# A change to a kernel

A Trainium2 kernel in Tile for eight cores. Each change is traced through the code before it is run; then its result is given, and at the end why.

## The reference

~~~python
import numpy as np
import jax
import jax.numpy as jnp
def _softmax(x, axis=-1):
    return jax.nn.softmax(x, axis=axis)
def _gelu(x):
    return jax.nn.gelu(x, approximate=True)
def _silu(x):
    return jax.nn.silu(x)
def _sigmoid(x):
    return jax.nn.sigmoid(x)
def _layernorm(x, axis=-1, eps=1e-05):
    m = jnp.mean(x, axis=axis, keepdims=True)
    v = jnp.var(x, axis=axis, keepdims=True)
    return (x - m) / jnp.sqrt(v + eps)
def _scatter_add(tgt, idx, src, axis=0):
    return tgt.at[idx].add(src)
def _segment_sum(src, seg, n):
    return jax.ops.segment_sum(src, seg, n)
kernel_name = 'mk_cond_resid_d1_seqx_r4_ac04f9'
def setup_float32(seed: int=0):
    np.random.seed(seed)
    _w = jnp.asarray
    def _rec_inputs():
        import jax
        import jax.numpy as jnp
        _rk = jax.random.key(0)
        x = -0.0003929 + 0.9999 * jax.random.normal(jax.random.fold_in(_rk, 1), (32, 64, 1024), jnp.float32)
        _lenS = 64 - jax.random.randint(jax.random.fold_in(_rk, 7), (32,), 0, max(1, 64 // 4) + 1, jnp.int32)
        _lenS2 = 64 - jax.random.randint(jax.random.fold_in(_rk, 8), (32,), 0, max(1, 64 // 4) + 1, jnp.int32)
        cond_512 = 0.00782532 + 1.00527 * jax.random.normal(jax.random.fold_in(_rk, 11), (32, 128), jnp.float32)
        return (x, cond_512)
    x, cond_512 = _rec_inputs()
    def _L0_cond_setup():
        import jax, jax.numpy as jnp
        from jax import lax
        import numpy as np
        CIN, COUT, K, STYLE_DIM = (64, 64, 3, 128)
        N_LAYERS = 4
        TYPES = ('same', 'upsample', 'same', 'downsample')
        SCALE = 1.0 / float(np.sqrt(CIN * K ** 2))
        EPS = 1e-08
        _BK = np.array([1.0, 3.0, 3.0, 1.0], dtype=np.float32)
        BLUR_K = _BK / _BK.sum()
        def _blur(x, kern, pad):
            B, C, _ = x.shape
            xp = jnp.pad(x, ((0, 0), (0, 0), (pad[0], pad[1])))
            w = jnp.broadcast_to(kern.astype(x.dtype)[None, None, :], (C, 1, kern.shape[0]))
            return lax.conv_general_dilated(xp, w, (1,), 'VALID', feature_group_count=C, dimension_numbers=('NCH', 'OIH', 'NCH'))
        def _conv_same(x, w):
            p = (K - 1) // 2
            return lax.conv_general_dilated(x[None], w, (1,), [(p, p)], dimension_numbers=('NCH', 'OIH', 'NCH'))[0]
        def _conv_down(x, w):
            return lax.conv_general_dilated(x[None], w, (2,), 'VALID', dimension_numbers=('NCH', 'OIH', 'NCH'))[0]
        def _conv_up(x, w_t):
            return lax.conv_transpose(x[None], w_t, (2,), 'VALID', dimension_numbers=('NCH', 'IOH', 'NCH'), transpose_kernel=True)[0]
        def _layer(x, style, w, b, mw, mb, typ):
            s = style @ mw.T + mb
            weight = SCALE * w * s[:, None, :, None]
            demod = lax.rsqrt(jnp.sum(weight * weight, axis=(2, 3)) + EPS)
            weight = weight * demod[:, :, None, None]
            blur_k = jnp.asarray(BLUR_K)
            if typ == 'same':
                out = jax.vmap(_conv_same)(x, weight) + b[None, :, None]
            elif typ == 'upsample':
                out = jax.vmap(_conv_up)(x, weight.transpose(0, 2, 1, 3)) + b[None, :, None]
                out = _blur(out, 2.0 * blur_k, (1, 1))
            elif typ == 'downsample':
                xb = _blur(x, blur_k, (2, 2))
                out = jax.vmap(_conv_down)(xb, weight) + b[None, :, None]
            else:
                raise NotImplementedError(typ)
            return out
        key = jax.random.key(0)
        ks = jax.random.split(key, 6)
        B, L = (16, 1024)
        return {'x': jax.random.normal(ks[0], (B, CIN, L), dtype=jnp.float32), 'style': jax.random.normal(ks[1], (B, STYLE_DIM), dtype=jnp.float32), 'weights': jax.random.normal(ks[2], (N_LAYERS, COUT, CIN, K), dtype=jnp.float32), 'biases': jax.random.normal(ks[3], (N_LAYERS, COUT), dtype=jnp.float32) * 0.1, 'mod_w': jax.random.normal(ks[4], (N_LAYERS, CIN, STYLE_DIM), dtype=jnp.float32) / np.sqrt(STYLE_DIM), 'mod_b': 1.0 + 0.1 * jax.random.normal(ks[5], (N_LAYERS, CIN), dtype=jnp.float32)}
    _L0_cond_all = _L0_cond_setup()
    _L0_cond_in = {k: v for k, v in _L0_cond_all.items() if k in ('weights', 'biases', 'mod_w', 'mod_b')}
    del _L0_cond_all
    return {'x': x, 'cond_512': cond_512, 'L0_cond_weights': _L0_cond_in['weights'], 'L0_cond_biases': _L0_cond_in['biases'], 'L0_cond_mod_w': _L0_cond_in['mod_w'], 'L0_cond_mod_b': _L0_cond_in['mod_b']}
def reference_float32(x, cond_512, L0_cond_weights, L0_cond_biases, L0_cond_mod_w, L0_cond_mod_b):
    import jax
    import jax.numpy as jnp
    def _L0_cond_ref(x, style, weights, biases, mod_w, mod_b):
        import jax, jax.numpy as jnp
        from jax import lax
        import numpy as np
        CIN, COUT, K, STYLE_DIM = (64, 64, 3, 128)
        N_LAYERS = 4
        TYPES = ('same', 'upsample', 'same', 'downsample')
        SCALE = 1.0 / float(np.sqrt(CIN * K ** 2))
        EPS = 1e-08
        _BK = np.array([1.0, 3.0, 3.0, 1.0], dtype=np.float32)
        BLUR_K = _BK / _BK.sum()
        def _blur(x, kern, pad):
            B, C, _ = x.shape
            xp = jnp.pad(x, ((0, 0), (0, 0), (pad[0], pad[1])))
            w = jnp.broadcast_to(kern.astype(x.dtype)[None, None, :], (C, 1, kern.shape[0]))
            return lax.conv_general_dilated(xp, w, (1,), 'VALID', feature_group_count=C, dimension_numbers=('NCH', 'OIH', 'NCH'))
        def _conv_same(x, w):
            p = (K - 1) // 2
            return lax.conv_general_dilated(x[None], w, (1,), [(p, p)], dimension_numbers=('NCH', 'OIH', 'NCH'))[0]
        def _conv_down(x, w):
            return lax.conv_general_dilated(x[None], w, (2,), 'VALID', dimension_numbers=('NCH', 'OIH', 'NCH'))[0]
        def _conv_up(x, w_t):
            return lax.conv_transpose(x[None], w_t, (2,), 'VALID', dimension_numbers=('NCH', 'IOH', 'NCH'), transpose_kernel=True)[0]
        def _layer(x, style, w, b, mw, mb, typ):
            s = style @ mw.T + mb
            weight = SCALE * w * s[:, None, :, None]
            demod = lax.rsqrt(jnp.sum(weight * weight, axis=(2, 3)) + EPS)
            weight = weight * demod[:, :, None, None]
            blur_k = jnp.asarray(BLUR_K)
            if typ == 'same':
                out = jax.vmap(_conv_same)(x, weight) + b[None, :, None]
            elif typ == 'upsample':
                out = jax.vmap(_conv_up)(x, weight.transpose(0, 2, 1, 3)) + b[None, :, None]
                out = _blur(out, 2.0 * blur_k, (1, 1))
            elif typ == 'downsample':
                xb = _blur(x, blur_k, (2, 2))
                out = jax.vmap(_conv_down)(xb, weight) + b[None, :, None]
            else:
                raise NotImplementedError(typ)
            return out
        out = x
        for i, typ in enumerate(TYPES):
            out = _layer(out, style, weights[i], biases[i], mod_w[i], mod_b[i], typ)
        return out
    x = x + _L0_cond_ref(x, cond_512, L0_cond_weights, L0_cond_biases, L0_cond_mod_w, L0_cond_mod_b)
    return x
_drawn_inputs = setup_float32
def setup_float32(seed=0):
    import zlib
    import numpy as np
    out = dict(_drawn_inputs(seed))
    spreads = {}
    factors = {}
    for name, (base, spread) in spreads.items():
        noise = np.random.default_rng([zlib.crc32(name.encode()), seed]).standard_normal(out[name].shape)
        drawn = base * np.exp(spread * noise) if base else spread * noise
        out[name] = jnp.asarray(drawn.astype(out[name].dtype))
    for name, factor in factors.items():
        out[name] = (out[name] * factor).astype(out[name].dtype)
    return out
def setup_inputs():
    return {k: jnp.asarray(v).astype(jnp.bfloat16) for k, v in setup_float32(0).items()}
def reference(**inputs):
    out = reference_float32(**{k: v.astype(jnp.float32) for k, v in inputs.items()})
    return jax.tree.map(lambda v: v.astype(jnp.bfloat16), out)
~~~

## The kernel

This version passes the check below. Lines that stand in the diff are not repeated here, as marked.

~~~python
import concourse.bass as bass
from concourse import mybir
from concourse.libnrt import (
    PhysicalAddress,
    get_dma_mask_from_physical,
    logical_to_physical_core_id,
)
F32 = mybir.dt.float32
# ... lines 9 to 20 stand in the diff
def kernel(tc, ins, outs):
    nc = tc.nc
    x, style = ins["x"], ins["cond_512"]
    w, bias = ins["L0_cond_weights"], ins["L0_cond_biases"]
    mw, mb = ins["L0_cond_mod_w"], ins["L0_cond_mod_b"]
# ... lines 26 to 169 stand in the diff
                    for c in range(2):
                        pe.matmul(
# ... lines 172 to 326 stand in the diff
~~~

## The check

Each version is built for the chip and then run in the instruction-level simulator with its race detector on. The run must end, and the outputs must be finite and agree with the reference within bounds. A version can fail by a data race, a semaphore race, a deadlock, NaN or inf, wrong values, a read of memory that it has not written, or a refusal by the build. The simulator fills memory that was never written with NaN and refuses most reads of bytes that still belong to an earlier tile. Tile gives a tile its slot at its first write; tiles of one tag take their slots in the order in which the code first writes them, while other ready work may be reordered; a deadlock over slots is found when the kernel is built. The race detector takes semaphore waits and drains, with what follows from them, as order. Queue order serves between TensorE's matmuls and transposes, except in the row-tile case below; on another engine it does not order a compute instruction's write after an earlier compute instruction's read, whatever the distance. It also counts as data races, when nothing orders them, two engines on one PSUM bank and 32-partition quadrant, reads included; two matmuls from different row tiles of one tiling mode into one bank and quadrant; and two Pool instructions in which different Q7 cores both read or both write the same 16 partitions, the cores being counted from each operand's start partition. A wait on an engine's compute instruction covers its earlier compute instructions. Most reads of SBUF or PSUM bytes last written under another tensor's name are refused, padding included.

## Change 1, to the kernel above

~~~diff
--- before.py
+++ after.py
@@ -9,12 +9,14 @@
 BF16 = mybir.dt.bfloat16
 ACT = mybir.ActivationFunctionType
 OP = mybir.AluOpType
-POOL = mybir.EngineType.Pool
+E = mybir.EngineType
 L = 1024
-CH = 512
-NCH = L // CH
+PAD = 3
 EPS = 1e-8 * 64 * 9
 CK = [1.0, 6.0, 15.0, 20.0, 15.0, 6.0, 1.0]
+CHUNKS = [(256, 256, 1, 0), (512, 256, 1, 0), (0, 256, 2, 768)]
+PIECES = [(252, 516), (0, 252), (516, 1024)]
+GROUPS = [(1, 4), (4, 8)]
 def input_shard_spec():
     ax = ("core_a", "core_b", "hbm")
     return {"x": (ax, None, None), "cond_512": (ax, None)}
@@ -26,144 +28,173 @@
     out = outs[0]
     pe, dve, act, pool = nc.tensor, nc.vector, nc.scalar, nc.gpsimd
     H = (slice(0, 64), slice(64, 128))
-    pid = nc.sync.partition_id()
     with tc.sbuf_pool(name="sb", bufs=1) as sb, tc.psum_pool(name="ps", bufs=1) as ps:
-        big = [0]
-        def bank(shape):
-            big[0] += 1
-            return ps.tile(shape, F32, name=f"bk{big[0]}", tag="bank", bufs=7)
-        mw_sb = sb.tile([128, 2, 128], BF16, name="mw_sb")
-        w_sb = sb.tile([128, 4, 192], BF16, name="w_sb")
-        st_sb = sb.tile([4, 128], BF16, name="st_sb")
-        mbb_sb = sb.tile([8, 64], BF16, name="mbb_sb")
-        X = sb.tile([128, 2, L], BF16, name="X")
+        n_bank = [0]
+        def bank(shape, tag="bank", bufs=5):
+            n_bank[0] += 1
+            return ps.tile(shape, F32, name=f"bk{n_bank[0]}", tag=tag, bufs=bufs)
+        edge_bank = lambda shape: bank(shape, "edge", 2)
+        T = lambda shape, dt, name: sb.tile(shape, dt, name=name)
+        zero = T([128, 64], BF16, "zero")
+        STY = T([128, 128], BF16, "STY")
+        MB = T([128, 64], BF16, "MB")
+        BI = T([128, 64], BF16, "BI")
+        warm = T([128, 1], F32, "warm")
+        eps = T([128, 1], F32, "eps")
+        mw_sb = T([128, 2, 128], BF16, "mw_sb")
+        w_sb = T([128, 4, 192], BF16, "w_sb")
+        X = T([128, 2, L], BF16, "X")
+        ident = T([128, 128], BF16, "ident")
+        CI = T([64, 7, 64], BF16, "CI")
+        Y = T([128, 2, L + 2 * PAD], BF16, "Y")
+        Z = T([128, 2, 20], F32, "Z")
+        Y2 = T([128, 2, 16], BF16, "Y2")
+        Y3 = T([128, 2, 16], F32, "Y3")
+        csz = [wd * ns for _, wd, ns, _ in CHUNKS]
+        Rcv = [T([128, 7, 2, c], BF16, f"rcv{j}") for j, c in enumerate(csz)]
+        O = [T([128, 2, c], BF16, f"O{j}") for j, c in enumerate(csz)]
+        styT = T([128, 2, 2, 2], BF16, "styT")
+        sty8 = styT[:].rearrange("p h a t -> p (h a t)")
+        mwT = T([128, 4, 64], BF16, "mwT")
+        WT = T([128, 4, 3, 64], BF16, "WT")
+        SQ = T([64, 4, 3, 64], BF16, "SQ")
+        s2q = T([64, 4, 8], BF16, "s2q")
+        s16 = T([128, 4, 4], F32, "s16")
+        sq = T([128, 4, 8], F32, "sq")
+        d16 = T([128, 4, 8], F32, "d16")
+        mbT = T([128, 4], F32, "mbT")
+        W1s = T([128, 2, 3, 64], BF16, "W1s")
+        W4s = T([128, 3, 64], F32, "W4s")
+        B0 = T([128, 2, 3, 64], BF16, "B0")
+        V = T([128, 2, 5, 64], BF16, "V")
+        W2c = T([128, 9, 64], BF16, "W2c")
+        G = T([128, 2, 7, 64], BF16, "G")
+        e23 = T([128, 2], F32, "e23")
+        dd = T([128, 2], F32, "dd")
+        db = T([128, 2], F32, "db")
+        sc2 = T([128, 2, 2], F32, "sc2")
+        sv = T([64, 8], BF16, "sv")
+        v3 = T([64, 8], F32, "v3")
+        v3b = T([64, 8], BF16, "v3b")
+        bt = T([128, 2], F32, "bt")
+        btt = T([128, 2], F32, "btt")
+        XB = T([128, 2, L], F32, "XB")
+        XE = T([128, 2, 2, 2], F32, "XE")
+        XBe = T([128, 2, 2, 5], BF16, "XBe")
         wv = w[:, :, :, :].rearrange("l o c k -> o l (c k)")
         xv = x[:, :, :].rearrange("(t h) c l -> t (h c) l", h=2)
-        nc.sync.dma_start(out=mw_sb[:], in_=mw[:, :, :].rearrange("(a b) c s -> (b c) a s", b=2))
-        nc.scalar.dma_start(out=w_sb[0:64], in_=wv)
-        nc.gpsimd.dma_start(out=st_sb[:], in_=style[:, :])
-        nc.sync.dma_start(out=mbb_sb[0:4], in_=mb[:, :])
-        nc.scalar.dma_start(out=mbb_sb[4:8], in_=bias[:, :])
-        nc.sync.dma_start(out=X[:, 0], in_=xv[0])
-        nc.scalar.dma_start(out=X[:, 1], in_=xv[1])
-        nc.sync.dma_start(out=w_sb[64:128, 1:3], in_=wv[:, 1:3])
-        ident = sb.tile([128, 128], BF16, name="ident")
-        pool.memset(ident[:], 0.0)
-        pool.affine_select(
-            out=ident[:], in_=ident[:], compare_op=OP.not_equal, fill=1.0,
-            base=0, pattern=[[-1, 128]], channel_multiplier=1,
-        )
-        CI = sb.tile([64, 7, 64], BF16, name="CI")
-        for k in range(7):
-            dve.tensor_scalar(CI[:, k], ident[0:64, 0:64], CK[k] / 32.0, None, op0=OP.mult)
-        eps = sb.tile([128, 1], F32, name="eps")
-        dve.memset(eps[:], EPS)
-        warm = sb.tile([128, 1], F32, name="warm")
-        act.activation(warm[:], eps[:], ACT.Sqrt)
-        Rcv = [[sb.tile([128, 2, CH], BF16, name=f"rcv{j}_{s}") for s in range(7)] for j in range(NCH)]
-        O = [sb.tile([128, 2, CH], BF16, name=f"O{j}") for j in range(NCH)]
+        wk = lambda rows, l, k: w_sb[rows, l].rearrange("p (c k) -> p k c", k=3)[:, k]
+        flat = lambda ap: ap.rearrange("p a b c -> p (a b c)")
+        def bc(ap, n):
+            return ap.unsqueeze(2).to_broadcast([ap.shape[0], 2, n])
         with tc.collective(
-            replica_groups=[list(range(8))],
-            shared_outs=[r[:] for rj in Rcv for r in rj],
-            sems=7 * NCH,
-        ) as cc:
-            p_st = bank([128, 512])
-            stv = p_st[:, 0:8].rearrange("p (a h t) -> p a h t", a=2, h=2)
-            pe.matmul(stv[:, 0], st_sb[:], ident[0:4, 0:4], start=True, stop=True)
-            pe.matmul(stv[:, 1], st_sb[:], ident[0:4, 0:4].rearrange("p (t h) -> p h t", t=2), start=True, stop=True)
-            styT = sb.tile([128, 2, 2, 2], BF16, name="styT")
-            dve.tensor_copy(styT[:].rearrange("p h a t -> p a h t"), stv)
-            p_mb = bank([128, 512])
+            replica_groups=[list(range(8))], shared_outs=[r[:] for r in Rcv], sems=7 * len(CHUNKS)
+        ) as cc, tc.manual_schedule(engines={E.PE, E.DVE, E.Activation, E.Pool, E.SP}):
+            S = bank([128, 512], "small", 1)
+            psv = S[:, 0:32].rearrange("p (l n) -> p l n", l=4)
+            p_mb = S[:, 32:36]
+            p_st = S[:, 40:48].rearrange("p (a h t) -> p a h t", a=2, h=2)
+            pdv = S[:, 64:96].rearrange("p (l n) -> p l n", l=4)
+            p_b = S[:, 96:104]
+            p_b2 = S[:, 104:106]
             def mm2(dst, lhsT, rhs, **kw):
                 for c in range(2):
                     pe.matmul(dst[H[c]], lhsT, rhs, **kw)
-            mm2(p_mb[:, 0:8], (mbb_sb[:]), ident[0:8, 0:8], start=True, stop=True)
-            mbT = sb.tile([128, 8], F32, name="mbT")
-            dve.tensor_copy(mbT[:], p_mb[:, 0:8])
+            def fill(n, cols):
+                for _ in range(n):
+                    mm2(S[:, 256 : 256 + cols], zero[:], zero[:, 0:1].to_broadcast([128, cols]), start=True, stop=True)
+            dve.memset(zero[:], 0.0)
+            dve.memset(STY[:], 0.0)
+            dve.memset(eps[:], EPS)
+            dve.memset(MB[:], 0.0)
+            dve.memset(BI[:], 0.0)
+            nc.sync.dma_start(out=STY[0:4], in_=style[:, :])
+            nc.scalar.dma_start(
+                out=mw_sb[:], in_=mw[:, :, :].rearrange("l c s -> (l c) s").rearrange("(p a) s -> p a s", a=2)
+            )
+            act.activation(warm[:], zero[:, 0:1], ACT.Sqrt)
+            nc.sync.dma_start(out=w_sb[0:64], in_=wv)
+            nc.scalar.dma_start(out=X[:, 0], in_=xv[0])
+            nc.sync.dma_start(out=MB[0:4], in_=mb[:, :])
+            nc.scalar.dma_start(out=BI[0:4], in_=bias[:, :])
+            nc.sync.dma_start(out=X[:, 1], in_=xv[1])
+            pool.memset(ident[:], 0.0)
+            pool.affine_select(
+                out=ident[:], in_=ident[:], compare_op=OP.not_equal, fill=1.0,
+                base=0, pattern=[[-1, 128]], channel_multiplier=1,
+            )
+            nc.gpsimd.dma_start(out=w_sb[64:128, 1:3], in_=wv[:, 1:3])
+            for ap in (Z[:], Y2[:], Y3[:], Y[:, :, 0:PAD], Y[:, :, L + PAD :]):
+                pool.memset(ap, 0.0)
+            for k in range(7):
+                dve.tensor_scalar(CI[:, k], ident[0:64, 0:64], CK[k] / 32.0, None, op0=OP.mult)
+            fill(8, 256)
+            pe.matmul(p_st[:, 0], STY[:], ident[:, 0:4], start=True, stop=True)
+            pe.matmul(p_st[:, 1], STY[:], ident[:, 0:4].rearrange("p (t h) -> p h t", t=2), start=True, stop=True)
+            dve.tensor_copy(styT[:].rearrange("p h a t -> p a h t"), p_st)
             p_mw = bank([128, 2, 128])
             for a in range(2):
                 pe.matmul(p_mw[:, a], mw_sb[:, a], ident[:], start=True, stop=True)
-            mwT = sb.tile([128, 4, 64], BF16, name="mwT")
-            act.copy(mwT[:], p_mw[:].rearrange("p a (b c) -> p (a b) c", b=2))
-            wk = lambda rows, l, k: w_sb[rows, l].rearrange("p (c k) -> p k c", k=3)[:, k]
-            WT = sb.tile([128, 4, 3, 64], BF16, name="WT")
-            SQ = sb.tile([64, 4, 3, 64], BF16, name="SQ")
-            p_wt = {}
-            for lp in (2, 0):
-                p_wt[lp] = bank([128, 2, 3, 64])
-                for l in (lp, lp + 1):
-                    for k in range(3):
-                        mm2(p_wt[lp][:, l - lp, k], (wk(H[0], l, k)), ident[0:64, 0:64], start=True, stop=True)
-            p_s = bank([128, 4, 8])
+            mwv = mwT[:].rearrange("p l c -> p (l c)").rearrange("p (q a) -> p a q", a=2)
+            dve.tensor_copy(mwv[:, :, 64:128], p_mw[:, :, 64:128])
+            act.copy(mwv[:, :, 0:64], p_mw[:, :, 0:64])
+            p_w23 = bank([128, 2, 3, 64])
+            p_w01 = bank([128, 2, 3, 64])
+            p_wt = {0: p_w01[:, 0], 1: p_w01[:, 1], 2: p_w23[:, 0], 3: p_w23[:, 1]}
+            for l in (2, 3, 0, 1):
+                for k in range(3):
+                    mm2(p_wt[l][:, k], wk(H[0], l, k), ident[0:64, 0:64], start=True, stop=True)
+            act.activation(SQ[:, 2], p_wt[2][0:64], ACT.Square)
+            dve.tensor_copy(WT[:, 3], p_wt[3])
             for l in range(4):
-                mm2(p_s[:, l], (mwT[:, l]), styT[:].rearrange("p h a t -> p (h a t)"), start=True, stop=True)
-            for lp in (2, 0):
-                act.activation(SQ[:, lp : lp + 2], p_wt[lp][0:64], ACT.Square)
-                dve.tensor_copy(WT[:, lp : lp + 2], p_wt[lp][:])
-            s_all = sb.tile([128, 4, 8], F32, name="s_all")
-            dve.tensor_tensor(s_all[:], p_s[:], mbT[:, 0:4].unsqueeze(2).to_broadcast([128, 4, 8]), op=OP.add)
-            s2q = sb.tile([64, 4, 8], BF16, name="s2q")
-            dve.tensor_tensor(s2q[:], s_all[0:64], s_all[0:64], op=OP.mult)
-            s16 = sb.tile([128, 4, 4], F32, name="s16")
-            for h in range(2):
-                pool.tensor_copy(s16[H[h]], s_all[H[h], :, 4 * h : 4 * h + 4])
-            p_d = bank([128, 4, 8])
-            for l in (2, 1, 0, 3):
-                for k in range(3):
-                    mm2(p_d[:, l], (SQ[:, l, k]), s2q[:, l], start=(k == 0), stop=(k == 2))
-            sq = sb.tile([128, 4, 8], F32, name="sq")
-            act.activation(sq[:], p_d[:], ACT.Sqrt, bias=eps[:])
-            d_all = sb.tile([128, 4, 8], F32, name="d_all")
-            dve.reciprocal(d_all[:], sq[:])
-            d16 = sb.tile([128, 4, 4], F32, name="d16")
-            for h in range(2):
-                dve.tensor_copy(d16[H[h]], d_all[H[h], :, 4 * h : 4 * h + 4])
-            W2c = sb.tile([128, 9, 64], BF16, name="W2c")
-            pA = bank([128, 5, 64])
-            pB = bank([128, 4, 64])
+                mm2(psv[:, l], MB[:], ident[:, l : l + 1].to_broadcast([128, 8]), start=True, stop=False, skip_group_check=True)
+            for l in (2, 3, 0, 1):
+                kw = dict(start=False, stop=True, skip_group_check=True)
+                pe.matmul(psv[H[0], l], mwT[:, l], sty8, **kw)
+                pe.matmul(psv[H[1], l, 0:4], mwT[:, l], sty8[:, 4:8], **kw)
+            act.activation(s2q[:], psv[0:64], ACT.Square)
+            dve.tensor_copy(s16[:], psv[:, :, 0:4])
+            act.activation(SQ[:, 0:2], p_w01[0:64], ACT.Square)
+            pool.tensor_scalar(W4s[:], WT[:, 3], s16[:, 3, 1:2], None, op0=OP.mult)
+            pool.tensor_tensor(e23[:], s16[:, 2, 2:4], s16[:, 1, 2:4], op=OP.mult)
+            pool.tensor_tensor(SQ[:, 3], WT[0:64, 3], WT[0:64, 3], op=OP.mult)
+            for t in range(2):
+                act.activation(W1s[:, t], p_wt[0], ACT.Copy, scale=s16[:, 0, 2 + t : 3 + t])
+            pA = edge_bank([128, 5, 64])
+            pB = edge_bank([128, 4, 64])
             first = {0: True, 1: True}
-            for t in (2, 0, 1):
+            def blur_w(t):
                 for par in (0, 1):
                     Ks = list(range(par, 7, 2))
                     u0 = Ks[0] - t
                     up = u0 % 2
                     pos = (u0 + 2) // 2 if up == 0 else (u0 + 1) // 2
-                    dst = (pA if up == 0 else pB)[:, pos : pos + len(Ks)]
                     mm2(
-                        dst, (wk(H[0], 1, t)), CI[:, par:7:2], start=first[up], stop=(t == 1), skip_group_check=True
+                        (pA if up == 0 else pB)[:, pos : pos + len(Ks)], wk(H[0], 1, t), CI[:, par:7:2],
+                        start=first[up], stop=(t == 1), skip_group_check=True,
                     )
                     first[up] = False
+            def demod(l):
+                for k in range(3):
+                    kw = dict(start=(k == 0), stop=(k == 2), skip_group_check=True)
+                    pe.matmul(pdv[H[0], l], SQ[:, l, k], s2q[:, l], **kw)
+                    pe.matmul(pdv[H[1], l, 0:4], SQ[:, l, k], s2q[:, l, 4:8], **kw)
+            def rsqrt(rows, l, cols):
+                act.activation(sq[rows, l, cols], pdv[rows, l, cols], ACT.Sqrt, bias=eps[rows])
+                dve.reciprocal(d16[rows, l, cols], sq[rows, l, cols])
+            blur_w(2)
+            demod(2)
+            rsqrt(slice(0, 128), 2, slice(0, 4))
+            dve.tensor_scalar(B0[:, 0], WT[:, 3], s16[:, 3, 0:1], d16[:, 2, 0:1], op0=OP.mult, op1=OP.mult)
+            act.activation(B0[:, 1], W4s[:], ACT.Copy, scale=d16[:, 2, 1:2])
+            blur_w(0)
+            blur_w(1)
+            mm2(p_mb, BI[:], ident[:, 0:4], start=True, stop=True)
+            demod(0)
+            demod(1)
+            dve.tensor_copy(mbT[:], p_mb)
             act.copy(W2c[:, 0:5], pA[:])
-            act.copy(W2c[:, 5:9], pB[:])
-            W1s = sb.tile([128, 2, 3, 64], BF16, name="W1s")
-            for t in range(2):
-                dve.tensor_scalar(W1s[:, t], WT[:, 0], s16[:, 0, 2 + t : 3 + t], None, op0=OP.mult)
-            W4s = sb.tile([128, 2, 3, 64], F32, name="W4s")
-            for t in range(2):
-                pool.tensor_scalar(W4s[:, t], WT[:, 3], s16[:, 3, t : t + 1], None, op0=OP.mult)
-            B0 = sb.tile([128, 2, 3, 64], BF16, name="B0")
-            for t in range(2):
-                dve.tensor_scalar(B0[:, t], W4s[:, t], d16[:, 2, t : t + 1], None, op0=OP.mult)
-            Y = sb.tile([128, 2, L], BF16, name="Y")
-            def conv(dst, c0, n, wts, src, taps, center):
-                order = [center] + [q for q in taps if q != center]
-                for i, q in enumerate(order):
-                    lo, hi = max(c0, -q), min(c0 + n, L - q)
-                    for r in range(2):
-                        for c in range(2):
-                            pe.matmul(
-                                dst[r][H[c], lo - c0 : hi - c0], wts(r, c, q), src[H[r], c, lo + q : hi + q],
-                                start=(i == 0), stop=(i == len(order) - 1), skip_group_check=True,
-                            )
-            def conv1(j):
-                p = [bank([128, CH]) for _ in range(2)]
-                conv(p, j * CH, CH, lambda r, c, q: W1s[H[r], c, q + 1], X, [-1, 0, 1], 0)
-                for r in range(2):
-                    act.activation(
-                        Y[:, r, j * CH : (j + 1) * CH], p[r][:], ACT.Identity,
-                        bias=mbT[:, 4:5], scale=d16[:, 0, r : r + 1],
-                    )
-            conv1(0)
+            dve.tensor_copy(W2c[:, 5:9], pB[:])
             pV = [bank([128, 5, 64]) for _ in range(2)]
             for t3 in range(3):
                 for r in range(2):
@@ -172,155 +203,200 @@
                             pV[r][H[c], t3 : t3 + 3], wk(H[r], 2, t3), B0[H[r], c],
                             start=(t3 == 0), stop=(t3 == 2), skip_group_check=True,
                         )
-            e23 = sb.tile([128, 2], F32, name="e23")
-            pool.tensor_tensor(e23[:], s16[:, 2, 2:4], s16[:, 1, 2:4], op=OP.mult)
-            V = sb.tile([128, 2, 5, 64], BF16, name="V")
-            for r in range(2):
-                dve.tensor_scalar(V[:, r], pV[r][:], e23[:, r : r + 1], None, op0=OP.mult)
-            conv1(1)
+            demod(3)
+            rsqrt(slice(0, 128), slice(0, 2), slice(0, 4))
+            dve.tensor_tensor(dd[:], d16[:, 0, 0:2], d16[:, 1, 0:2], op=OP.mult)
+            dve.tensor_scalar(db[:], d16[:, 1, 0:2], mbT[:, 0:1], None, op0=OP.mult)
+            for s0 in range(2):
+                dve.tensor_scalar(V[:, 0, s0:5:2], pV[0][:, s0:5:2], e23[:, 0:1], None, op0=OP.mult)
+                act.activation(V[:, 1, s0:5:2], pV[1][:, s0:5:2], ACT.Copy, scale=e23[:, 1:2])
+            act.activation(sv[:], psv[0:64, 2], ACT.Copy, scale=mbT[0:64, 1:2])
+            act.copy(WT[:, 2], p_wt[2])
+            def conv1(j, on_dve):
+                c0, c1 = PIECES[j]
+                p = [bank([128, 512]) for _ in range(2)]
+                for i, q in enumerate((0, -1, 1)):
+                    lo, hi = max(c0, -q), min(c1, L - q)
+                    for r in range(2):
+                        for c in range(2):
+                            pe.matmul(
+                                p[r][H[c], lo - c0 : hi - c0], W1s[H[r], c, q + 1], X[H[r], c, lo + q : hi + q],
+                                start=(i == 0), stop=(i == 2), skip_group_check=True,
+                            )
+                for r in range(2):
+                    dst, src = Y[:, r, PAD + c0 : PAD + c1], p[r][:, 0 : c1 - c0]
+                    if r in on_dve:
+                        dve.tensor_scalar(dst, src, dd[:, r : r + 1], db[:, r : r + 1], op0=OP.mult, op1=OP.add)
+                    else:
+                        act.activation(dst, src, ACT.Identity, scale=dd[:, r : r + 1], bias=db[:, r : r + 1])
+            conv1(0, (0,))
             pG = [bank([128, 7, 64]) for _ in range(2)]
             us = [-2, 0, 2, 4, 6, -1, 1, 3, 5]
-            for i, u in enumerate(us):
-                s0 = u % 2
-                ns = 3 if s0 == 0 else 2
-                q0 = (s0 + u - 4) // 2 + 3
-                for r in range(2):
-                    for c in range(2):
-                        pe.matmul(
-                            pG[r][H[c], q0 : q0 + ns], W2c[H[r], i], V[H[r], c, s0:5:2],
-                            start=(i == 0), stop=(i == 8), skip_group_check=True,
-                        )
-            G = sb.tile([128, 2, 7, 64], BF16, name="G")
-            dve.tensor_scalar(G[:, 0], pG[0][:], d16[:, 1, 0:1], None, op0=OP.mult)
-            act.activation(G[:, 1], pG[1][:], ACT.Copy, scale=d16[:, 1, 1:2])
-            sv = sb.tile([64, 8], BF16, name="sv")
-            b2x = sb.tile([128, 1], F32, name="b2x")
-            pool.tensor_scalar(b2x[:], mbT[:, 5:6], 2.0, None, op0=OP.mult)
-            dve.tensor_scalar(sv[:], s_all[0:64, 2], b2x[0:64], None, op0=OP.mult)
-            p_b = ps.tile([128, 512], F32, name="p_b", tag="small")
+            def g_part(lst):
+                for i in lst:
+                    u = us[i]
+                    s0 = u % 2
+                    ns = 3 if s0 == 0 else 2
+                    q0 = (s0 + u - 4) // 2 + 3
+                    for r in range(2):
+                        for c in range(2):
+                            pe.matmul(
+                                pG[r][H[c], q0 : q0 + ns], W2c[H[r], i], V[H[r], c, s0:5:2],
+                                start=(i == 0), stop=(i == 8), skip_group_check=True,
+                            )
+            g_part(range(9))
+            for k in range(3):
+                pe.matmul(p_b[0:64], WT[0:64, 2, k], sv[:], start=(k == 0), stop=(k == 2))
+            rsqrt(slice(0, 64), 2, slice(4, 8))
+            rsqrt(slice(0, 128), 3, slice(0, 4))
+            dve.scalar_tensor_tensor(v3[:], p_b[0:64], 2.0, d16[0:64, 2], op0=OP.mult, op1=OP.mult)
+            dve.scalar_tensor_tensor(v3b[:], v3[:], mbT[0:64, 2:3], psv[0:64, 3], op0=OP.add, op1=OP.mult)
             for k in range(3):
                 for c in range(2):
-                    pe.matmul(p_b[H[c], 0:8], WT[0:64, 2, k], sv[:], start=(k == 0), stop=(k == 2))
-            v3 = sb.tile([64, 8], F32, name="v3")
-            dve.tensor_tensor(v3[:], p_b[0:64, 0:8], d_all[0:64, 2], op=OP.mult)
-            v3b = sb.tile([64, 8], BF16, name="v3b")
-            dve.scalar_tensor_tensor(v3b[:], v3[:], mbT[0:64, 6:7], s_all[0:64, 3], op0=OP.add, op1=OP.mult)
-            p_b2 = ps.tile([128, 512], F32, name="p_b2", tag="small")
-            for k in range(3):
-                for c in range(2):
-                    pe.matmul(p_b2[H[c], 0:8], WT[0:64, 3, k], v3b[:], start=(k == 0), stop=(k == 2))
-            bt = sb.tile([128, 2], F32, name="bt")
-            for h in range(2):
-                cols = slice(4 * h + 2, 4 * h + 4)
-                dve.tensor_tensor(bt[H[h]], p_b2[H[h], cols], d_all[H[h], 3, cols], op=OP.mult)
-            btt = sb.tile([128, 2], F32, name="btt")
-            dve.tensor_scalar(btt[:], bt[:], mbT[:, 7:8], None, op0=OP.add)
-            XB = sb.tile([128, 2, L], F32, name="XB")
-            for t in range(2):
-                pool.tensor_scalar(XB[:, t], X[:, t], btt[:, t : t + 1], None, op0=OP.add)
-            XE = sb.tile([128, 2, 2, 2], F32, name="XE")
-            xe_src = X[:].rearrange("p t (a b) -> p t a b", b=2)[:, :, 0 : 512 : 511]
-            pool.tensor_scalar(XE[:], xe_src, mbT[:, 7:8], None, op0=OP.add)
-            Ye = sb.tile([128, 2, 12], BF16, name="Ye")
-            Z = sb.tile([128, 2, 20], F32, name="Z")
-            Y2 = sb.tile([128, 2, 16], BF16, name="Y2")
-            Y3 = sb.tile([128, 2, 16], F32, name="Y3")
-            XBe = sb.tile([128, 2, 2, 5], BF16, name="XBe")
-            for tl in (Ye, Z, Y2, Y3):
-                pool.memset(tl[:], 0.0)
-            for t in range(2):
-                for sd in range(2):
-                    a = 0 if sd == 0 else L - 5
-                    pool.tensor_scalar(
-                        Ye[:, t, 1 + 5 * sd : 6 + 5 * sd], Y[:, t, a : a + 5], d16[:, 1, t : t + 1], None, op0=OP.mult
-                    )
-            pz = [ps.tile([128, 2, 2, 10], F32, name=f"pz{r}", tag="bank", bufs=7) for r in range(2)]
-            yev = Ye[:].rearrange("p t (s e) -> p t s e", s=2)
-            for r in range(2):
-                for k in (0, 2, 1):
-                    if k == 1:
-                        o_, n, a = 1, 4, 1
-                    else:
-                        o_, n, a = 0, 5, (1 if k == 0 else 0)
                     pe.matmul(
-                        pz[r][H[r], :, :, o_ : o_ + 2 * n - 1 : 2], wk(H[r], 1, k), yev[H[r], :, :, a : a + n],
-                        start=(k == 0), stop=(k == 1), skip_group_check=True,
-                    )
-            for r in range(2):
-                for t in range(2):
-                    dve.tensor_scalar(
-                        Z[H[r], t, 1:19].rearrange("p (s e) -> p s e", s=2), pz[r][H[r], t, :, 0:9],
-                        s16[H[r], 1, t : t + 1], mbT[H[r], 5:6], op0=OP.mult, op1=OP.add,
-                    )
-            def blur(dst, src4, n, sc, tmpn):
-                a = sb.tile([128, 2, 2, n], F32, name=tmpn + "a")
-                b = sb.tile([128, 2, 2, n], F32, name=tmpn + "b")
-                pool.tensor_tensor(a[:], src4[:, :, :, 1 : 1 + n], src4[:, :, :, 2 : 2 + n], op=OP.add)
-                pool.tensor_tensor(b[:], src4[:, :, :, 0:n], src4[:, :, :, 3 : 3 + n], op=OP.add)
-                for t in range(2):
-                    dve.scalar_tensor_tensor(a[:, t], a[:, t], 3.0, b[:, t], op0=OP.mult, op1=OP.add)
-                    dve.tensor_scalar(dst[:, t], a[:, t], sc(t), None, op0=OP.mult)
-            sc2 = sb.tile([128, 2, 2], F32, name="sc2")
-            pool.tensor_scalar(sc2[:, 0], s16[:, 2, 0:2], 0.25, None, op0=OP.mult)
-            pool.tensor_scalar(sc2[:, 1], s16[:, 3, 0:2], 0.125, None, op0=OP.mult)
-            blur(
-                Y2[:, :, 1:15].rearrange("p t (s e) -> p t s e", s=2), Z[:].rearrange("p t (s e) -> p t s e", s=2),
-                7, lambda t: sc2[:, 0, t : t + 1], "b2",
-            )
-            p3 = [ps.tile([128, 2, 2, 6], F32, name=f"p3{r}", tag="bank", bufs=7) for r in range(2)]
-            y2v = Y2[:].rearrange("p t (s e) -> p t s e", s=2)
-            for r in range(2):
-                for k in range(3):
-                    pe.matmul(p3[r][H[r]], WT[H[r], 2, k], y2v[H[r], :, :, k : k + 6], start=(k == 0), stop=(k == 2))
-            for r in range(2):
-                for t in range(2):
-                    dve.tensor_scalar(
-                        Y3[H[r], t, 2:14].rearrange("p (s e) -> p s e", s=2), p3[r][H[r], t],
-                        d16[H[r], 2, t : t + 1], mbT[H[r], 6:7], op0=OP.mult, op1=OP.add,
-                    )
-            blur(XBe, Y3[:].rearrange("p t (s e) -> p t s e", s=2), 5, lambda t: sc2[:, 1, t : t + 1], "b3")
-            p4 = [ps.tile([128, 2, 2], F32, name=f"p4{r}", tag="bank", bufs=7) for r in range(2)]
-            for k in range(3):
+                        p_b2[H[c]], WT[0:64, 3, k], v3b[:, 4 * c + 2 : 4 * c + 4], start=(k == 0), stop=(k == 2)
+                    )
+            for a, b in ((0, 4), (4, 7)):
+                dve.tensor_copy(G[:, 0, a:b], pG[0][:, a:b])
+                act.copy(G[:, 1, a:b], pG[1][:, a:b])
+            dve.tensor_tensor(bt[:], p_b2, d16[:, 3, 2:4], op=OP.mult)
+            dve.tensor_scalar(btt[:], bt[:], mbT[:, 3:4], None, op0=OP.add)
+            def xb(a, b, t, eng):
+                if eng is act:
+                    act.activation(XB[:, t, a:b], X[:, t, a:b], ACT.Identity, bias=btt[:, t : t + 1])
+                else:
+                    eng.tensor_scalar(XB[:, t, a:b], X[:, t, a:b], btt[:, t : t + 1], None, op0=OP.add)
+            xb(256, 512, 0, act)
+            xb(256, 512, 1, act)
+            def main(j):
+                c0, wd, ns, stride = CHUNKS[j]
+                n = wd * ns
+                p = [bank([128, n]) for _ in range(2)]
+                order = [3, 0, 1, 2, 4, 5, 6]
+                for i, q in enumerate(order):
+                    for r in range(2):
+                        for c in range(2):
+                            src = Y[H[r], c, c0 + q : c0 + q + max(n, (ns - 1) * stride + wd)]
+                            if ns > 1:
+                                src = bass.AP(src.tensor, src.offset, [list(src.ap[0]), [stride, ns], [1, wd]])
+                            pe.matmul(p[r][H[c]], G[H[r], c, q], src, start=(i == 0), stop=(i == 6))
+                return p
+            def finish(j, p):
+                c0, wd, ns, stride = CHUNKS[j]
                 for r in range(2):
-                    for c in range(2):
-                        pe.matmul(
-                            p4[r][H[c]], WT[H[r], 3, k], XBe[H[r], c, :, k : k + 3 : 2], start=(k == 0), stop=(k == 2)
+                    sc = d16[:, 3, 2 + r : 3 + r]
+                    for s_ in range(ns):
+                        a, b, o_ = c0 + s_ * stride, c0 + s_ * stride + wd, s_ * wd
+                        lo, hi = (2 if a == 0 else 0), (wd - 2 if b == L else wd)
+                        dve.scalar_tensor_tensor(
+                            O[j][:, r, o_ + lo : o_ + hi], p[r][:, o_ + lo : o_ + hi], sc,
+                            XB[:, r, a + lo : a + hi], op0=OP.mult, op1=OP.add,
                         )
-            for r in range(2):
-                for sd in range(2):
-                    j, a = (0, 0) if sd == 0 else (NCH - 1, CH - 2)
-                    dve.scalar_tensor_tensor(
-                        O[j][:, r, a : a + 2], p4[r][:, sd], d16[:, 3, 2 + r : 3 + r], XE[:, r, sd],
-                        op0=OP.mult, op1=OP.add,
-                    )
-            for j in range(NCH):
-                c0 = j * CH
-                p = [bank([128, CH]) for _ in range(2)]
-                conv(p, c0, CH, lambda r, c, q: G[H[r], c, q + 3], Y, list(range(-3, 4)), 0)
-                a = 2 if j == 0 else 0
-                b = CH - 2 if j == NCH - 1 else CH
-                for r in range(2):
-                    dve.scalar_tensor_tensor(
-                        O[j][:, r, a:b], p[r][:, a:b], d16[:, 3, 2 + r : 3 + r], XB[:, r, c0 + a : c0 + b],
-                        op0=OP.mult, op1=OP.add,
-                    )
-                for arm in tc.SwitchCoreId([POOL], n=256):
+            def send(j):
+                for arm in tc.SwitchCoreId([E.Pool], n=256):
                     rank = arm.logical % 8
                     node = arm.node_id_4
                     phys = [logical_to_physical_core_id(arm.logical - rank + i, node) for i in range(8)]
                     if rank:
                         pa = PhysicalAddress.from_phys(phys[0], node_id=node)
                         cc.remote_dma(
-                            Rcv[j][rank - 1][:], O[j][:], remote_sem=cc.sems[7 * j + rank - 1],
+                            Rcv[j][:, rank - 1], O[j][:], remote_sem=cc.sems[7 * j + rank - 1],
                             pid=pa.pnc, routing_id=pa.rid,
                             dma_engine_mask=get_dma_mask_from_physical(phys[rank], phys[0]),
                         )
                     else:
-                        cc.wait_entry_barrier(synchronizes=[Rcv[j][0][:]])
+                        cc.wait_entry_barrier(synchronizes=[Rcv[j][:]])
                         for s in range(7):
                             n = get_dma_mask_from_physical(phys[s + 1], phys[0]).bit_count()
-                            cc.wait_inc(cc.sems[7 * j + s], n, acquire=[Rcv[j][s][:]])
-                ov = out[:, :, c0 : c0 + CH].rearrange("(r t h) c l -> r (h c) t l", t=2, h=2)
-                nc.sync.dma_start(out=ov[0], in_=O[j][:], cond=(pid == 0))
-                for s in range(7):
-                    nc.sync.dma_start(out=ov[s + 1], in_=Rcv[j][s][:], cond=(pid == 0))
+                            cc.wait_inc(cc.sems[7 * j + s], n, acquire=[Rcv[j][:, s]])
+            ov = out[:, :, :].rearrange("(q h) c l -> (h c) q l", h=2)
+            pid = nc.sync.partition_id()
+            def store(j, r0, r1):
+                c0, wd, ns, stride = CHUNKS[j]
+                src = O[j][:] if r0 == 0 else Rcv[j][:, r0 - 1 : r1 - 1].rearrange("p r t c -> p (r t) c")
+                for s_ in range(ns):
+                    a = c0 + s_ * stride
+                    nc.sync.dma_start(
+                        out=ov[:, 2 * r0 : 2 * r1, a : a + wd], in_=src[:, :, s_ * wd : (s_ + 1) * wd],
+                        cond=(pid == 0),
+                    )
+            conv1(1, ())
+            p0 = main(0)
+            conv1(2, ())
+            finish(0, p0)
+            send(0)
+            xe_src = X[:].rearrange("p t (a b) -> p t a b", b=2)[:, :, 0:512:511]
+            pool.tensor_scalar(XE[:], xe_src, mbT[:, 3:4], None, op0=OP.add)
+            pool.tensor_scalar(sc2[:, 0], s16[:, 2, 0:2], 0.25, None, op0=OP.mult)
+            pool.tensor_scalar(sc2[:, 1], s16[:, 3, 0:2], 0.125, None, op0=OP.mult)
+            xb(512, 768, 0, act)
+            xb(512, 768, 1, act)
+            for a, b in ((0, 256), (768, 1024)):
+                for t in range(2):
+                    xb(a, b, t, act)
+            pz = [edge_bank([128, 2, 2, 10]) for r in range(2)]
+            for r in range(2):
+                for k, o_, n, a in ((0, 0, 5, 1), (2, 0, 5, 0), (1, 1, 4, 1)):
+                    e0 = Y[H[r], 0, PAD - 1 + a : PAD - 1 + a + n]
+                    e4 = bass.AP(e0.tensor, e0.offset, [list(e0.ap[0]), [L + 2 * PAD, 2], [L - 4, 2], [1, n]])
+                    pe.matmul(
+                        pz[r][H[r], :, :, o_ : o_ + 2 * n - 1 : 2], wk(H[r], 1, k), e4,
+                        start=(k == 0), stop=(k == 1), skip_group_check=True,
+                    )
+            p1 = main(1)
+            for r in range(2):
+                for sd in range(2):
+                    dve.tensor_tensor(
+                        Z[H[r], :, 1 + 9 * sd : 10 + 9 * sd], pz[r][H[r], :, sd, 0:9], bc(s16[H[r], 1, 0:2], 9),
+                        op=OP.mult,
+                    )
+            dve.tensor_scalar(Z[:, :, 1:19], Z[:, :, 1:19], mbT[:, 1:2], None, op0=OP.add)
+            def blur(dst, src4, n, sc, nm):
+                a = T([128, 2, 2, n], F32, nm + "a")
+                b = T([128, 2, 2, n], F32, nm + "b")
+                dve.tensor_tensor(a[:], src4[:, :, :, 1 : 1 + n], src4[:, :, :, 2 : 2 + n], op=OP.add)
+                dve.tensor_tensor(b[:], src4[:, :, :, 0:n], src4[:, :, :, 3 : 3 + n], op=OP.add)
+                dve.scalar_tensor_tensor(flat(a[:]), flat(a[:]), 3.0, flat(b[:]), op0=OP.mult, op1=OP.add)
+                dve.tensor_tensor(dst, a[:].rearrange("p t s n -> p t (s n)"), bc(sc, 2 * n), op=OP.mult)
+            blur(Y2[:, :, 1:15], Z[:].rearrange("p t (s e) -> p t s e", s=2), 7, sc2[:, 0], "b2")
+            finish(1, p1)
+            send(1)
+            p3 = [edge_bank([128, 2, 2, 6]) for r in range(2)]
+            y2v = Y2[:].rearrange("p t (s e) -> p t s e", s=2)
+            for r in range(2):
+                for k in range(3):
+                    pe.matmul(p3[r][H[r]], WT[H[r], 2, k], y2v[H[r], :, :, k : k + 6], start=(k == 0), stop=(k == 2))
+            p2 = main(2)
+            for r in range(2):
+                dve.tensor_tensor(
+                    Y3[H[r], :, 2:14], p3[r][H[r]].rearrange("p t s n -> p t (s n)"), bc(d16[H[r], 2, 0:2], 12),
+                    op=OP.mult,
+                )
+            dve.tensor_scalar(Y3[:, :, 2:14], Y3[:, :, 2:14], mbT[:, 2:3], None, op0=OP.add)
+            blur(
+                XBe[:].rearrange("p t s n -> p t (s n)"), Y3[:].rearrange("p t (s e) -> p t s e", s=2),
+                5, sc2[:, 1], "b3",
+            )
+            p4 = [edge_bank([128, 2, 2]) for r in range(2)]
+            for k in range(3):
+                for r in range(2):
+                    for c in range(2):
+                        pe.matmul(
+                            p4[r][H[c]], WT[H[r], 3, k], XBe[H[r], c, :, k : k + 3 : 2],
+                            start=(k == 0), stop=(k == 2),
+                        )
+            finish(2, p2)
+            for r in range(2):
+                for sd in range(2):
+                    dve.scalar_tensor_tensor(
+                        O[2][:, r, 510 * sd : 510 * sd + 2], p4[r][:, sd], d16[:, 3, 2 + r : 3 + r], XE[:, r, sd],
+                        op0=OP.mult, op1=OP.add,
+                    )
+            send(2)
+            store(0, 0, 1)
+            store(1, 0, 1)
+            for j in range(3):
+                if j == 2:
+                    store(2, 0, 1)
+                for g in GROUPS:
+                    store(j, *g)
~~~

### Trace

1. The diff, hunk by hunk.
- Header: `E` replaces `POOL`, and `CHUNKS`, `PIECES`, `GROUPS` and `PAD` replace the two 512-column chunks.
- Allocation: PSUM tags become `bank` (5), `edge` (2) and `small` (1). `Rcv[j]` becomes one `[128, 7, 2, c]` tile per chunk, and `Y` gains 3 padding columns per side.
- Prologue: `st_sb` and `mbb_sb` become zeroed 128-row `STY`, `MB` and `BI`. A manual schedule covers five engines. The small matmul results `psv`, `p_mb`, `p_st`, `pdv`, `p_b` and `p_b2` share one tile `S`.
- Modulation: mod_b is added in PSUM by matmuls into `psv`, in place of a DVE add into `s_all`.
- Demodulation, `blur_w`, `pV` and `pG`: reordered. `d16` is now `[128, 4, 8]`, and d1 folds into `dd` and `db`.
- Main part: three chunks, with `conv1` pieces, edges, sends on 21 semaphores, and grouped stores.

2. PSUM space: 5 + 2 + 1 = 8 tiles of at most one bank. `[128, 7, 64]` F32 is 1792 bytes and `[128, 512]` is 2048. The total is exactly the 8 banks of the partition.

3. Can the `bank` slots form a cycle under the fixed order? First writes run `p_mw`, `p_w23`, `p_w01`, `pV[0]`, `pV[1]`, which fill five. The two of `conv1(0)` take the places of `p_mw` and `p_w01`, whose last reader is the copy into `W1s`, written before `conv1(0, (0,))`. `pG` takes two of those of `pV[0]`, `pV[1]` and `p_w23`, already read into `V` and `WT`. Later, `conv1(1)` and `main(0)` take the one that `pG` left, those of both `conv1(0)` tiles and one of `pG`. `G` is copied before them. `main(1)` needs one slot of `p0`, and `finish(0, p0)` precedes it. `main(2)` can take the slots of `p0[1]` and the first of `conv1(2)`, both read by then. Every needed reader is earlier in the code, so no cycle appears. For `edge`, `pA`/`pB`, `pz`, `p3` and `p4` each follow the last read of the pair before.

4. Tile `S`, columns: `psv` 0 to 31, `p_mb` 32 to 35, `p_st` 40 to 47, `pdv` 64 to 95, `p_b` 96 to 103, `p_b2` 104 to 105, fill 256 to 511. The data ranges do not overlap where two values are live (`p_b` and `p_b2` are disjoint). All of it lies in one bank, though, so the written-bits have to be followed. Per the Trainium skill's PSUM page, a matmul that starts a group clears the bits over the whole 2 KiB bank on the quadrants it writes. The data stays. A later matmul that does not start adds where the bit is set and overwrites where it is clear.

5. Which groups of `S` stay open across another start? The `p_st` pair are single matmuls. `demod(l)` runs k = 0, 1, 2 with the two halves in different quadrants, so neither half clears the other, and each group ends before the next starts. `p_b` is three consecutive matmuls. `p_b2` alternates halves only. Those close.

6. The remaining group is `psv`. The first loop is `for l in range(4): mm2(psv[:, l], MB[:], ident[:, l : l + 1].to_broadcast([128, 8]), start=True, stop=False, skip_group_check=True)`. The bits by hand, on the lower half (quadrants 0 and 1):
- l = 0: clears the bank, writes mod_b[0] to columns 0 to 7, sets bits 0 to 7.
- l = 1: clears the bank, bits 0 to 7 included, and sets 8 to 15.
- l = 2: clears again and sets 16 to 23.
- l = 3: clears again and sets only 24 to 31.
The upper half behaves alike in quadrants 2 and 3.

7. The second loop runs l = 2, 3, 0, 1 with `start=False`. For l = 2, the bits of columns 16 to 23 are clear, so `mwT[:, 2]` times `sty8` overwrites mod_b[2]. For l = 3 the bits are set and the product is added. For l = 0 and l = 1 they are clear, so both are overwritten. No other matmul falls between the loops to set those bits.

8. Does this clearing really hold in the checked machine? The passing kernel leans on it. In `pA`, only the first matmul of the bank has `start=first[up]`, and later ones reach `pA[:, 4]`, which it did not write. `pV` starts on positions 0 to 2 and later writes 3 and 4, in banks with earlier users. Those need the start to clear columns it does not write. `skip_group_check=True` turns off a group check and does not change bits.

9. What follows in value? The reference has `s = style @ mw.T + mb`, with mod_b about 1.0. Layers 0, 1 and 2 get `style @ mw.T` alone, whose spread is also about 1. `s2q`, `s16`, `sv`, `e23`, `W1s` and `sc2` all read it, and demodulation cannot restore it, because s varies by input channel and its sign changes. The numbers stay finite.

10. Does a worse fault come first? `mwT`, `SQ` and `d16` are written over every part read: `rsqrt` writes layers 0, 1 and 3 in columns 0 to 3, layer 2 in 0 to 3 on 128 rows and 4 to 7 on 64 rows, which `d16[0:64, 2]` needs. `STY`, `MB` and `BI` are zeroed before their 4-row DMAs.

11. Y coverage: `main(0)` reads x positions 253 to 514, inside piece (252, 516). `main(1)` reads 509 to 770 after `conv1(2)`. `main(2)` reaches padded columns 0 to 1029, the ends zeroed by Pool. `pz` columns 0, 2, 4, 6, 8 and 1, 3, 5, 7 cover the 0 to 8 that are read.

12. Operands: Pool touches SBUF only. `v3` and `v3b` each take one PSUM tensor. ACT and DVE both read `psv`, but it is one tile and Tile orders two engines on one bank. Semaphore indices are 7j + 0 to 6, with 21 reserved. `Rcv[j][:, rank - 1]` has O's shape.

13. Forecast: no cycle, unwritten read or unordered access showed up. The loss of mod_b in three of four layers happens on every schedule, since TensorE writes PSUM in issue order. The run should end with finite outputs well away from the reference.

Verdict before the run: it gives wrong values (chance of passing: 8 in 100).

### Result

The version gave wrong values.

~~~text
AssertionError: relative error 6.560991e-01 > 2e-2
assert 0.6560991174714077 < 0.02
~~~

## Trying a fix

Steps 6 and 7 found this fault: relative error 6.560991e-01 against the bound 2e-2 (printed again as 0.6560991174714077 and 0.02) fits finite outputs with mod_b lost in layers 0, 1 and 2. The repair must keep the bits of all four layers set, so only the first mod_b matmul of each half may start.

~~~diff
--- before.py
+++ after.py
@@ -148,5 +148,5 @@
             dve.tensor_copy(WT[:, 3], p_wt[3])
             for l in range(4):
-                mm2(psv[:, l], MB[:], ident[:, l : l + 1].to_broadcast([128, 8]), start=True, stop=False, skip_group_check=True)
+                mm2(psv[:, l], MB[:], ident[:, l : l + 1].to_broadcast([128, 8]), start=(l == 0), stop=False, skip_group_check=True)
             for l in (2, 3, 0, 1):
                 kw = dict(start=False, stop=True, skip_group_check=True)
~~~

The start at l = 0 clears the bank in each half. Layers 1 to 3 then overwrite clear columns and set their bits, and all four products add onto mod_b. Stale bits from `p_st` are cleared by that start. Tiles, slots and order stay as they were. The remaining risk is a second wrong value hidden by the large error; the batch indices, the folded d1 and the edge columns, recounted, agree with the reference. Chance of passing: 92 in 100.

The patched version passed the check.

The run confirms that with `start=(l == 0)` all four layers keep mod_b in the simulator; the patched version was not run on a chip. The patch cures the fault and gives up nothing of the change. The try's "only the first mod_b matmul of each half may start" is too strict: each layer could also start its own group if its product followed before the next start.

## Why change 1 failed

The deciding rule is from the Trainium skill's PSUM page: a starting matmul clears the written-bits of the whole 2 KiB bank on the quadrants it writes, and a later non-starting one overwrites where the bit is clear. Before the change each `p_s[:, l]` matmul was complete in itself, and DVE added mod_b into `s_all`, so no group stayed open. A chip would be harmed too: the page reports the clearing as measured on trn2, with no error raised.

The trace in hindsight. The forecast was right. Steps 6 and 7 decided it, and they hold; on the upper half the products reach only the first four columns of each strip, which are the only ones read there. Step 8 supports the clearing with `pA` and `pV`, and the one-line repair passing bears it out for the simulator. Step 5's other groups of `S` hold under the same rule, and the patched version keeps them unchanged. The doubts closed in steps 2, 3 and 10 to 12 (bank count, slot cycle, unwritten reads, operands) are borne out by the patched version passing with those lines unchanged.

To carry over. When several accumulation groups are packed into one PSUM bank and seeded in a loop before their later matmuls, follow the written-bits strip by strip: on the same quadrants, each further starting matmul makes the earlier open strips be overwritten instead of added to.
